# A change to a kernel

A Trainium2 kernel in raw Bass. Each change is traced through the code before it is run; then its result is given, and at the end why.

## The inputs

From the reference program:

~~~python
kernel_name = 'mk_conv_preact_d4_conv_nchw128_r2_4c5b57'
~~~

The reference program's inputs, by name, type and shape:

~~~text
x: float32 [16, 64, 32, 32]
L0_conv_W_in: float32 [128, 64]
L0_conv_conv_w: float32 [64, 1, 4]
L0_conv_conv_b: float32 [64]
L0_conv_W_xproj: float32 [8, 64]
L0_conv_W_dt: float32 [64, 4]
L0_conv_b_dt: float32 [64]
L0_conv_A_log: float32 [64, 2]
L0_conv_D_param: float32 [64]
L0_conv_W_out: float32 [64, 64]
L0_conv_ln_g: float32 [64]
L0_conv_ln_b: float32 [64]
L1_conv_gamma: float32 [64]
L1_conv_beta: float32 [64]
L1_conv_w_lbp: float32 [64, 64, 3, 3]
L1_conv_w_1x1: float32 [64, 64, 1, 1]
L1_conv_b_1x1: float32 [64]
L2_conv_w1: float32 [32, 64]
L2_conv_b1: float32 [32]
L2_conv_a1: float32 []
L2_conv_w2: float32 [32, 64]
L2_conv_b2: float32 [32]
L2_conv_a2: float32 []
L2_conv_wa: float32 [64, 64]
L2_conv_ba: float32 [64]
L2_conv_aa: float32 []
L3_conv_theta_s: float32 [64, 2]
L3_conv_w_dw: float32 [64]
L3_conv_w_pw: float32 [64, 64]
~~~

## The kernel

This version passes the check below. Parts that the changes do not touch are left out, as marked.

~~~python
import numpy as np
import concourse.bass as bass
from concourse import mybir
from concourse.alu_op_type import AluOpType as ALU
from contextlib import ExitStack
F32 = mybir.dt.float32
F32R = mybir.dt.float32r
BF16 = mybir.dt.bfloat16
ACT = mybir.ActivationFunctionType
AX = mybir.AxisListType
P = 128
IMAGES, C, HH, WW = 16, 64, 32, 32
L = HH * WW
HALF = L // 2
PAIRS = IMAGES // 2
# ... lines 16 to 19 left out
CHUNKS = L // P
PW = WW + 2
EPS = 1e-5
# ... lines 23 to 40 left out
    def link(self, ins):
        self.k += 1
        ins.then_inc(self.sem, 1)
        self.eng.wait_ge(self.sem, self.base + self.k)
# ... lines 45 to 51 left out
def need(eng, sem, value):
    if not (isinstance(value, int) and value <= 0):
        eng.wait_ge(sem, value)
# ... lines 55 to 58 left out
def build(nc, x, pack, out):
    with ExitStack() as ctx:
        def sb(name, shape, dt=F32):
            return ctx.enter_context(nc.sbuf_tensor(name, shape, dt))
        X = sb("X", [P, PAIRS, L])
        W = sb("W", [P, NPACK])
        RA = sb("RA", [P, PAIRS, L])
        RB = sb("RB", [P, 2 * PAIRS * L])
        R = sb("R", [P, 12 * L], F32R)
        WS = sb("WS", [P, 2, 9, P], F32R)
# ... lines 69 to 73 left out
        PS = ctx.enter_context(nc.psum_tensor("PS", [P, 8, HALF], F32))
        def mat(name, w=P):
            return W[:, OFF[name]:OFF[name] + w]
        def col(name, n=P):
            return W[0:n, OFF[name]:OFF[name] + 1]
        def bank(n):
            return PS[:, n, :]
# ... lines 81 to 86 left out
        def half(t, p, h):
            if isinstance(p, int):
                return t[:, p, h * HALF:(h + 1) * HALF]
            return t[:, bass.ds(p, 1), h * HALF:(h + 1) * HALF].rearrange("p a n -> p (a n)")
        at = [0]
# ... lines 92 to 102 left out
        MV = small(PAIRS, 2)
        GS = small(PAIRS, 2)
        SQ = small(PAIRS)
        VAR = small(PAIRS)
        MHALF = small(PAIRS)
        SC = small(PAIRS)
        SH = small(PAIRS)
        SB = small(PAIRS)
        TB = small(PAIRS)
        BM = small(2, PAIRS)
# ... lines 113 to 119 left out
        MX = small(2, CHUNKS, 2)
# ... lines 121 to 125 left out
        TMP = RB[:, PAIRS * L:2 * PAIRS * L]
# ... lines 127 to 140 left out
        LBP = TMP[:, 4 * L:4 * L + 9 * P]
        def padded(n):
            return R[:, n * PW * PW:(n + 1) * PW * PW].rearrange("p (a c) -> p a c", a=PW)
        UH, UL = [padded(0), padded(1)], [padded(2), padded(3)]
        UF = [TMP[:, b * L:(b + 1) * L] for b in range(2)]
        GF = [TMP[:, (2 + b) * L:(3 + b) * L] for b in range(2)]
        YF = [TMP[:, (4 + b) * L:(5 + b) * L] for b in range(2)]
        def inner(u):
# ... lines 149 to 166 stand in the diff
        CG = 16
        D = RB[:, 0:PAIRS * L].rearrange("p (c g) -> p c g", c=C)
        AM = [[RB[:, PAIRS * L + (2 * n + a) * CG * P:PAIRS * L + (2 * n + a + 1) * CG * P]
               .rearrange("p (c m) -> p c m", c=CG) for a in range(2)] for n in range(2)]
        D1 = [EX[:, i * HALF:(i + 1) * HALF] for i in range(2)]
        HATV, HATW = [EX[:, i * HALF:(i + 1) * HALF].rearrange("p (c y) -> p c y", c=CG) for i in (2, 3)]
        E = RA.rearrange("p b n -> p (b n)").rearrange("p (x g c) -> p x g c", g=4, c=C)
        S3 = RB[:, 0:PAIRS * L].rearrange("p (b n) -> p b n", b=PAIRS)
        names = """packed lbp_in zero_done exp_a wdt_mm setup_done dve_step act_step pool_step
            stat_ready group_mm var_ready pow_done coef_ready
# ... lines 177 to 190 left out
        def transposed_out(copy, n):
            q, xb = divmod(n, 8)
            src = bank(n % 4).rearrange("p (x a c) -> p x a c", x=4, a=2)
# ... lines 194 to 197 left out
        def back_out(copy, n):
            q, xb = divmod(n, 8)
            src = bank(n % 4).rearrange("p (x b y) -> p x b y", x=4, b=4)
            dst = S3[:, 4 * q:4 * q + 4, :].rearrange("p b (y x) -> p x b y", x=WW)[:, 4 * xb:4 * xb + 4]
            return copy(dst, src)
        @block.sync
        def _(sp):
            sp.dma_start(W[:, :], pack[:, 0:NPACK]).then_inc(s["packed"], 16)
            sp.dma_start(LBP, pack[:, NPACK:NPACK + 9 * P]).then_inc(s["lbp_in"], 16)
            for p in range(PAIRS):
# ... lines 208 to 216 stand in the diff
                            for r in places[e]:
                                k = 2 * e + par
                                sp.dma_start(stack(b, par, e)[r:r + CR, :].bitcast(F32),
                                             src[k * CR:(k + 1) * CR, :].bitcast(F32))\
                                    .then_inc(s["stack_in"], 16)
            for q in range(3):
                stacked(q, q)
            with sp.Fori(1, 3) as k:
                for c in range(3):
                    stacked(3 * k + c, c)
            sp.wait_ge(s["stack_in"], 16 * NMOVES * (PAIRS + 1))
            for p in range(PAIRS):
                sp.wait_ge(s["res_done"], 2 * p + 2)
                sp.dma_start(od[:, p, :], X[:, p, :]).then_inc(s["stored"], 16)
            sp.wait_ge(s["stored"], 16 * PAIRS)
        @block.vector
# ... lines 233 to 254 stand in the diff
                return v.bn_stats(BST[:, bass.ds(p, 1), h, :].rearrange("p a k -> p (a k)"), half(X, p, h))
            link(v.memset(MHALF, -0.5))
            link(v.memset(EPSC, EPS))
            link(v.memset(ONE, 1.0))
            v.wait_ge(s["packed"], 16)
            link(v.tensor_copy(IB[:, :], mat("ident")))
            for par in range(2):
                q = slice(par * C, (par + 1) * C)
                o = slice(OFF["wout"] + par * C, OFF["wout"] + (par + 1) * C)
                link(v.tensor_reduce(MEANO[q], W[q, o], AX.X, ALU.add))
                link(v.tensor_scalar(MEANO[q], MEANO[q], 1.0 / C, None, ALU.mult))
# ... lines 266 to 276 left out
            v.tensor_scalar(ANEG, AEXP, -1.0, None, ALU.mult).then_inc(s["setup_done"], 1)
# ... lines 278 to 314 left out
            def scan(p, h):
# ... lines 316 to 318 left out
                for j in range(STATE):
                    first = 0.0 if h == 0 else tB[0][j][:, HALF - 1:HALF]
# ... lines 321 to 334 left out
            def norm(p, h):
                n = 2 * p + h
                v.wait_ge(s["r_done"], n + 1)
                v.tensor_tensor(tR[h], bank(5), tR[h], ALU.mult).then_inc(s["o_read"], 1)
# ... lines 339 to 346 left out
            def turn(p, h, lead=True, lag=True):
# ... lines 348 to 372 left out
            mean, msq, b0, b1 = MV[:, :, 0], MV[:, :, 1], BM[:, 0, :], BM[:, 1, :]
# ... lines 374 to 381 left out
            v.tensor_reduce(BS, BM, AX.X, ALU.add).then_inc(s["stat_ready"], 1)
            v.wait_ge(s["group_mm"], 3)
# ... lines 384 to 386 left out
            v.tensor_scalar(BT[:, 3:4], BT[:, 3:4], EPS, None, ALU.add).then_inc(s["var_ready"], 1)
            v.wait_ge(s["pow_done"], 3)
            link(v.tensor_tensor(BT[:, 5:6], BT[:, 4:5], col("gamma"), ALU.mult))
            link(v.tensor_tensor(BT[:, 6:7], BT[:, 5:6], BT[:, 0:1], ALU.mult))
            link(v.tensor_tensor(BT[:, 6:7], col("beta"), BT[:, 6:7], ALU.subtract))
            link(v.tensor_scalar(SB, SC, BT[:, 5:6], None, ALU.mult))
            v.tensor_scalar(TB, SH, BT[:, 5:6], BT[:, 6:7], ALU.mult, ALU.add).then_inc(s["coef_ready"], 1)
            v.wait_ge(s["coef_ready"], 3)
            def low(p, b):
                v.wait_ge(s["uh_done"], p + 1)
# ... lines 397 to 414 stand in the diff
                    i = stats(p, h)
                return i
# ... lines 417 to 439 stand in the diff
                need(v, s["lo_done"], 2 * q + h - 1)
                v.scalar_tensor_tensor(EF[h], ER[h], OMA, EQ[h], ALU.mult, ALU.add).then_inc(s["zf_done"], 1)
            def biased(q, c):
                v.wait_ge(s["asm_mm"], 2 * q + c + 1)
                ba = mat("ba").unsqueeze(1).to_broadcast([P, CHUNKS // 2, P])
                v.tensor_tensor(VT.rearrange("p (c m) -> p c m", c=CHUNKS // 2),
                                bank(6 + c).rearrange("p (c m) -> p c m", c=CHUNKS // 2),
                                ba, ALU.add).then_inc(s["asm_read"], 1)
            def values(q, b, c):
                v.wait_ge(s["asm_read"], 2 * q + c + 1)
                vh = V[b][:, c * 4:c * 4 + 4, :].rearrange("p c m -> p (c m)")
                v.tensor_scalar(vh, VT, 0.0, col("aa"), ALU.min, ALU.mult).then_inc(s["v_part"], 1)
# ... lines 452 to 463 stand in the diff
                link(v.tensor_reduce(MXX[:, par], MX[:, par], AX.X, ALU.max))
                link(v.tensor_copy(MB[:, par, :, 0], MXX[:, par]))
                v.tensor_tensor(MB[:, par, :, 1], MXX[:, par], MB[:, par, :, 0], ALU.subtract)\
                    .then_inc(s["m_ready"], 1)
            def scaled(p, h):
                v.wait_ge(s["acc_read"], 2 * p + h + 1)
                v.wait_ge(s["rec_done"], 2 * p + h + 1)
                link(v.tensor_tensor(OT[h], OT[h], RC[:, h * HALF:(h + 1) * HALF], ALU.mult))
            def residual(p, h):
                v.tensor_tensor(half(X, p, h), OT[h], half(X, p, h), ALU.add).then_inc(s["x2_done"], 1)
# ... lines 474 to 483 stand in the diff
                            biased(p + 1, n - 7)
                        if n in (7, 9):
                            values(p + 1, (b + 1) % 3, n // 9)
                        if n == 12:
                            both_parts(p + 1, 0)
                    if lag:
                        if n in (5, 6):
                            scaled(p - 1, n - 5)
                            residual(p - 1, n - 5)
                        if n in (10, 11):
# ... lines 494 to 511 stand in the diff
                    attend(3 * k + c + 1, (c + 1) % 3)
                ch.leave(2)
            attend(PAIRS - 1, 1, lead=False)
            for h in range(2):
                scaled(PAIRS - 1, h)
# ... lines 517 to 523 stand in the diff
            def hats(g):
                if g >= 2:
                    v.wait_ge(s["s2_mm"], (g - 1) * CG // 4)
                for a, th in ((0, "thy"), (1, "thx")):
                    tv = mat(th, C)[:, g * CG:(g + 1) * CG].unsqueeze(2).to_broadcast([P, CG, WW])
                    link(v.tensor_tensor(HATV, grid, tv, ALU.add))
                    link(v.tensor_scalar(HATW, HATV, -1.0, 1.0, ALU.mult, ALU.add))
                    link(v.scalar_tensor_tensor(HATW, HATV, 1.0, HATW, ALU.add, ALU.min))
                    for q in range(4):
                        r = slice(32 * q, 32 * q + 32)
# ... lines 534 to 540 left out
            for n in range(16):
                v.wait_ge(s["s1_mm"], n + 1)
                need(v, s["s2_mm"], n - 1)
                v.tensor_copy(D1[n % 2], bank(n % 2)).then_inc(s["s1_copied"], 1)
# ... lines 545 to 549 left out
            with v.Fori(0, PAIRS // 2) as k:
                for j in range(4):
                    v.wait_ge(s["pw_mm"], 4 * k + j + 1)
                    v.tensor_tensor(half(X, 2 * k + j // 2, j % 2), bank(4 + j),
                                    half(X, 2 * k + j // 2, j % 2), ALU.add).then_inc(s["res_done"], 1)
        @block.scalar
        def _(a):
# ... lines 557 to 571 left out
            def soft(p, h):
# ... lines 573 to 575 left out
                act(tE[h], bank(0), ACT.Abs, bias=col("bdt")).then_inc(s["dta_read"], 1)
                need(a, s["da_done"], n - 1)
                need(a, s["dtx_done"], n - 1)
                act(tM[h], bank(0), ACT.Relu, bias=col("bdt")).then_inc(s["dt_read"], 1)
# ... lines 580 to 595 left out
            def square(p, h):
# ... lines 597 to 599 left out
                act(tQ[h], bank(5), ACT.Square).then_inc(s["sq_done"], 1)
# ... lines 601 to 606 left out
            def turn(p, h, lead=True, lag=True):
# ... lines 608 to 628 left out
            turn(PAIRS - 1, 0, lead=False)
            turn(PAIRS - 1, 1, lead=False)
            square(PAIRS - 1, 1)
            inverse_sd(PAIRS - 1, 1)
            def high(p, b):
                a.wait_ge(s["u_ready"], p + 1)
                need(a, s["conv_mm"], 2 * p - 2)
                act(inner(UH[b]), UF[b].rearrange("p (y x) -> p y x", y=HH), ACT.Copy)\
                    .then_inc(s["uh_done"], 1)
# ... lines 638 to 647 stand in the diff
                act(EQ[h], bank(6 + h), ACT.Identity, bias=AB, scale=col("a12"))
                act(ER[h], bank(6 + h), ACT.Relu, bias=col("b12")).then_inc(s["z_read"], 1)
            def high_z(q, h):
# ... lines 651 to 657 stand in the diff
                if par == 0:
                    need(a, s["pv_done"], 2 * (CHUNKS * p + j - SLOTS + 1))
                    need(a, s["add_done"], 6 * p + (-2, -2, -1, 0, 1, 1, 2, 3)[j])
                for h in range(2):
                    a.wait_ge(s["t_mm"], 32 * p + 2 * n + h + 1)
                    act(slot[:, h * HALF:(h + 1) * HALF], bank(4 + h), ACT.Exp).then_inc(s["p_ready"], 1)
            def max_rows(q, b, par):
                for h in range(2):
                    a.wait_ge(s["mrow_mm"], 4 * q + 2 * par + h + 1)
                    act(stack(b, par, 0)[96:98, h * HALF:(h + 1) * HALF], PS[96:98, 6 + h, :],
                        ACT.Copy).then_inc(s["m_copied"], 1)
            def product_out(p, h):
                a.wait_ge(s["pv_done"], 2 * CHUNKS * p + 2 * CHUNKS - 1 + h)
                if isinstance(p, int) and p == PAIRS - 1:
                    a.wait_ge(s["x2_done"], 2 * p + h - 1)
                act(OT[h], bank(h), ACT.Copy).then_inc(s["acc_read"], 1)
            def inverse(p, h):
# ... lines 675 to 677 left out
                act(RC[:, q], bank(6 + h), ACT.Ln).then_inc(s["sum_read"], 1)
                a.wait_ge(s["sum_read"], n + 1)
                act(RC[:, q], RC[:, q], ACT.Exp, scale=-1.0).then_inc(s["rec_done"], 1)
            def attend(p, b, lead=True, lag=True):
                for n in range(2 * CHUNKS):
                    probs(p, n)
                    if n == 0:
                        max_rows(p, b, 1)
                    if n in (1, 2) and lead:
                        parts(p + 2, n - 1)
                    if n in (2, 3) and lag:
                        product_out(p - 1, n - 2)
                    if n in (3, 4) and lead:
                        high_z(p + 2, n - 3)
                    if n in (4, 5) and lag:
                        inverse(p - 1, n - 4)
# ... lines 694 to 699 stand in the diff
                    high_z(q, h)
            max_rows(0, 0, 0)
            attend(0, 0, lag=False)
            with a.Fori(0, 2) as k:
                for c in range(3):
                    attend(3 * k + c + 1, (c + 1) % 3)
            attend(PAIRS - 1, 1, lead=False)
            for h in range(2):
# ... lines 708 to 714 stand in the diff
            def copy(o, i):
                return act(o, i, ACT.Copy)
            for n in range(0, 16, 2):
                a.wait_ge(s["tr_mm"], n + 1)
                transposed_out(copy, n).then_inc(s["tr_act"], 1)
            for n in range(16):
                a.wait_ge(s["s2_mm"], n + 1)
                act(E[:, :, :, 4 * n:4 * n + 4].rearrange("p x g c -> p c g x"),
                    bank(2 + n % 2).rearrange("p (c g x) -> p c g x", c=4, g=4), ACT.Copy)\
                    .then_inc(s["s2_copied"], 1)
            for n in range(0, 16, 2):
                a.wait_ge(s["bk_mm"], n + 1)
                back_out(copy, n).then_inc(s["bk_act"], 1)
        @block.gpsimd
# ... lines 729 to 740 stand in the diff
            for p in range(PAIRS):
                need(g, s["xz_mm"], p - 1)
                g.tensor_scalar(G[p % 2], X[:, p, :], SC[:, p:p + 1], SH[:, p:p + 1], ALU.mult, ALU.add)\
                    .then_inc(s["g_ready"], 1)
                g.wait_ge(s["g_ready"], p + 1)
                g.tensor_scalar(X[:, p, :], X[:, p, :], col("lnb"), None, ALU.add).then_inc(s["xb_done"], 1)
            def soft(p, h):
# ... lines 748 to 751 left out
                g.tensor_tensor(tM[h], tM[h], tE[h], ALU.subtract).then_inc(s["dt_done"], 1)
                g.wait_ge(s["dt_done"], n + 1)
                g.tensor_tensor(tU[h], tM[h], half(XS, p, h), ALU.mult).then_inc(s["dtx_done"], 1)
            def output(p, h):
# ... lines 756 to 759 left out
                g.tensor_tensor(tY[h], tY[h], half(ZS, p, h), ALU.mult).then_inc(s["y_done"], 1)
# ... lines 761 to 765 left out
            with g.Fori(1, PAIRS) as p:
# ... lines 767 to 770 left out
                output(p, 0)
                ch.leave(PAIRS - 1)
            output(PAIRS - 1, 1)
# ... lines 774 to 789 stand in the diff
                g.tensor_scalar(GB[q % 3], X[:, m, :], SC[:, m:m + 1], SH[:, m:m + 1], ALU.mult, ALU.add)\
                    .then_inc(s["gb_ready"], 1)
            def low_z(q):
                for h in range(2):
                    g.wait_ge(s["hi_done"], 2 * q + h + 1)
# ... lines 795 to 801 stand in the diff
                    g.wait_ge(s["p_ready"], 32 * p + 2 * LAST[j] + 2)
                    if j % 4 == 1:
                        need(g, s["sum_mm"], 2 * p)
                    for par in range(2):
                        first = PT[(j - 1) % SLOTS][par] if j % 4 == 1 else SA[grp][par]
                        i = g.tensor_tensor(SA[grp][par], first, PT[j % SLOTS][par], ALU.add)
                    i.then_inc(s["add_done"], 1)
# ... lines 809 to 837 stand in the diff
               W[0:2 * RANK, OFF["dtr"]:OFF["dtr"] + P]).then_inc(s["wdt_mm"], 1)
            group(0)
            t.wait_ge(s["coef_ready"], 1)
            def project(p, b):
# ... lines 842 to 844 left out
                for w, o in (("winx", 0), ("winz", 2)):
                    for h in range(2):
                        i = mm(bank(4 * b + o + h), mat(w), G[b][:, h * HALF:(h + 1) * HALF])
# ... lines 848 to 856 left out
            def dt(p, h):
                n = 2 * p + h
                need(t, s["dt_read"], n)
                mm(bank(0), WDT[:, :], half(XS, p, h)).then_inc(s["dt_mm"], 1)
# ... lines 861 to 866 left out
            def project_out(p, h):
# ... lines 868 to 870 left out
                mm(bank(5), mat("wout"), tY[h]).then_inc(s["o_mm"], 1)
            def variance(p, h):
# ... lines 873 to 875 left out
                mm(bank(6), mat("mean64"), tQ[h]).then_inc(s["v_mm"], 1)
            def turn(p, h, lead=True, lag=True):
# ... lines 878 to 890 left out
            turn(0, 0, lag=False)
            turn(0, 1)
            with t.Fori(1, PAIRS - 1) as p:
                turn(p, 0)
                turn(p, 1)
            turn(PAIRS - 1, 0, lead=False)
            turn(PAIRS - 1, 1, lead=False)
            project_out(PAIRS - 1, 1)
            variance(PAIRS - 1, 1)
# ... lines 900 to 948 stand in the diff
                    at = h * HALF + c * P
                    i = mm(PS[:, 6 + h, c * P:(c + 1) * P], GB[b][:, at:at + P], mat("wa"))
                i.then_inc(s["asm_mm"], 1)
            def rows(q, b, n, h):
                par, tile = divmod(n, CHUNKS)
                if n == 0 and h == 0:
                    t.wait_ge(s["stack_in"], 16 * NMOVES * q + 16 * NMOVES)
                need(t, s["s_read"], 32 * q + 2 * n + h - 1)
                mm(bank(2 + h), stack(b, par, 0)[0:96, tile * P:(tile + 1) * P],
                   stack(b, par, 1)[0:96, h * HALF:(h + 1) * HALF]).then_inc(s["s_mm"], 1)
            def max_rows(q, par):
                if par == 0:
                    t.wait_ge(s["asm_read"], 2 * q + 2)
                t.wait_ge(s["m_ready"], 2 * q + par + 1)
                for h in range(2):
                    if par:
                        t.wait_ge(s["m_copied"], 4 * q + h + 1)
                    for c in range(4):
                        i = mm(PS[96:98, 6 + h, c * P:(c + 1) * P], MB[:, par, 4 * h + c, :], IB[:, :])
                    i.then_inc(s["mrow_mm"], 1)
            def scores(p, b, n):
# ... lines 970 to 972 left out
                for h in range(2):
                    need(t, s["p_ready"], 32 * p + 2 * n + h - 1)
                    mm(bank(4 + h), stack(b, par, 1)[0:98, j * P:(j + 1) * P],
                       stack(b, par, 0)[0:98, h * HALF:(h + 1) * HALF]).then_inc(s["t_mm"], 1)
# ... lines 977 to 987 left out
            def sums(p, h):
                if h == 0:
                    t.wait_ge(s["add_done"], 6 * p + 6)
                if isinstance(p, int) and p == PAIRS - 1:
                    t.wait_ge(s["sum_read"], 2 * p)
                elif isinstance(p, int) and p == PAIRS - 2:
                    t.wait_ge(s["m_copied"], 4 * PAIRS)
                else:
                    t.wait_ge(s["z_read"], 2 * p + 7 + h)
                for grp in range(2):
                    for par in range(2):
                        i = mm(PS[par * C:(par + 1) * C, 6 + h, :], mat("ones", C),
                               SA[grp][par][:, h * HALF:(h + 1) * HALF], start=(grp == 0), stop=(grp == 1))
# ... lines 1001 to 1007 stand in the diff
                        rows(p + 1, (b + 1) % 3, n, 0)
                    if n >= 4:
                        products(p, b, n // 2 - 2, n % 2)
                    elif lag:
                        tail(p - 1, (b + 2) % 3, n)
                    if n == 0:
                        max_rows(p, 1)
                    if n in (1, 2) and lead:
                        operands(p + 2, (b + 2) % 3, n - 1)
                    if n in (4, 5) and lag:
# ... lines 1018 to 1038 stand in the diff
            attend(PAIRS - 1, 1, lead=False)
            for n in range(4):
# ... lines 1041 to 1048 stand in the diff
                    t.wait_ge(s["g3_act"], 2 * q + 2)
                    t.wait_ge(s["g3_pool"], 2 * q + 2)
                if n >= 4:
                    t.wait_ge(s["tr_dve" if n % 2 else "tr_act"], (n - 4) // 2 + 1)
                for c in range(4):
                    xx = 4 * xb + c
                    src = G3[:, 4 * q:4 * q + 4, :].rearrange("p b (y x) -> p x (b y)", x=WW)[:, xx]
                    i = t.transpose(PS[:, n % 4, c * P:(c + 1) * P], src, mat("ident"))
# ... lines 1057 to 1081 left out
            for n in range(16):
# ... lines 1083 to 1085 left out
                for c in range(4):
                    xx = 4 * xb + c
                    src = E[:, xx, 2 * q:2 * q + 2, :].rearrange("p a c -> p (a c)")
# ... lines 1089 to 1092 left out
            for j in range(4):
                mm(bank(4 + j), mat("wpw"), half(S3, j // 2, j % 2)).then_inc(s["pw_mm"], 1)
            with t.Fori(1, PAIRS // 2) as k:
                for j in range(4):
                    t.wait_ge(s["res_done"], 4 * k + j - 3)
                    mm(bank(4 + j), mat("wpw"), half(S3, 2 * k + j // 2, j % 2)).then_inc(s["pw_mm"], 1)
# ... lines 1099 to 1101 left out
        for par in range(2):
# ... lines 1103 to 1117 left out
        e, par = divmod(k, 2)
# ... lines 1119 to 1121 left out
    for par in range(2):
# ... lines 1123 to 1129 left out
    for name, key in (("cb", "L0_conv_conv_b"), ("bdt", "L0_conv_b_dt"), ("dpar", "L0_conv_D_param"),
                      ("lng", "L0_conv_ln_g"), ("lnb", "L0_conv_ln_b"), ("gamma", "L1_conv_gamma"),
                      ("beta", "L1_conv_beta"), ("b11", "L1_conv_b_1x1"), ("wdw", "L3_conv_w_dw")):
# ... lines 1133 to 1146 left out
def kernel(**inputs):
# ... lines 1148 to 1152 left out
    args = [nc.dram_tensor(n, a.shape, F32, kind="ExternalInput").ap() for n, a in arrays.items()]
    args.append(nc.dram_tensor("out", arrays["x"].shape, F32, kind="ExternalOutput").ap())
    build(nc, *args)
    return run_bass_kernel_spmd(nc, [arrays], core_ids=[0]).results[0]["out"]
~~~

## The check

Each version is built for the chip and then run in the instruction-level simulator with its race detector on. The run must end, and the outputs must be finite and agree with the reference within bounds. A version can fail by a data race, a semaphore race, a deadlock, NaN or inf, wrong values, a read of memory that it has not written, or a refusal by the build. The simulator fills memory that was never written with NaN and refuses most reads of bytes that still belong to an earlier tile.

## Change 1, to the kernel above

~~~diff
--- before.py
+++ after.py
@@ -149,18 +149,24 @@
             return u[:, 1:HH + 1, 1:WW + 1]
         def stack(b, par, e):
             k = 2 * par + e
-            return R[:, (4 * b + k) * L:(4 * b + k + 1) * L]
+            k += 4 * ((b + 2) % 3)
+            return R[:, k * L:(k + 1) * L]
         G3 = RA
         SLOTS = 4
         PT = [[RB[:, (2 * n + par) * L:(2 * n + par + 1) * L] for par in range(2)] for n in range(SLOTS)]
         SA = [[RB[:, (8 + 2 * g + par) * L:(9 + 2 * g + par) * L] for par in range(2)] for g in range(2)]
         V = [v.rearrange("p (c m) -> p c m", c=CHUNKS)
-             for v in (RB[:, 12 * L:13 * L], RB[:, 13 * L:14 * L], RA[:, 4, :])]
+             for v in (RA[:, 4, :], RB[:, 12 * L:13 * L], RB[:, 13 * L:14 * L])]
         GB = [RB[:, 14 * L:15 * L], RA[:, 5, :], RA[:, 6, :]]
         RC = RB[:, 15 * L:16 * L]
         OT = [RA[:, 7, 0:HALF], RA[:, 7, HALF:L]]
         EQ, ER, EF, (VT, _) = [[RA[:, i, h * HALF:(h + 1) * HALF] for h in range(2)] for i in range(4)]
-        ZH, ZL = [WS[:, i, :, :].rearrange("p a b -> p (a b)")[:, 0:L] for i in range(2)]
+        ZEARLY = [R[:, i * L:(i + 1) * L] for i in (5, 6)]
+        ZLATE = [WS[:, i, :, :].rearrange("p a b -> p (a b)")[:, 0:L] for i in range(2)]
+        def parts_of(q):
+            return ZEARLY if isinstance(q, int) and q < 2 else ZLATE
+        PER = 27
+        FILLS = {(6, 1): 10, (7, 0): 11, (7, 1): 11}
         STEPS = [(0, 0), (1, 0), (0, 1), (1, 1)] + [(j, par) for j in range(2, CHUNKS) for par in range(2)]
         LAST = [2, 3] + list(range(5, 2 * CHUNKS, 2))
         NMOVES = 12
@@ -208,9 +214,14 @@
                 sp.dma_start(X[:, p, :], xd[:, p, :]).then_inc(x_in[p], 16)
             def stacked(q, b):
                 need(sp, s["t_mm"], 32 * q - 64)
+                if isinstance(q, int) and q == 1:
+                    sp.wait_ge(s["conv_mm"], 2 * PAIRS)
+                if isinstance(q, int) and q == 2:
+                    sp.wait_ge(s["stack_in"], 32 * NMOVES)
                 sp.wait_ge(s["hi_done"], 2 * q + 2)
-                for src, places in ((ZH, ((0, 32), (0, 64))), (ZL, ((64,), (32,)))):
-                    if src is ZL:
+                zh, zl = parts_of(q)
+                for src, places in ((zh, ((0, 32), (0, 64))), (zl, ((64,), (32,)))):
+                    if src is zl:
                         sp.wait_ge(s["lo_done"], 2 * q + 2)
                     for par in range(2):
                         for e in range(2):
@@ -233,22 +244,28 @@
         def _(v):
             ch = Chain(v, s["dve_step"])
             link = ch.link
-            def coefs(turn):
-                for p in range(PAIRS):
+            def coefs_stat(lo=0, hi=PAIRS):
+                for p in range(lo, hi):
                     i = v.bn_aggr(MV[:, p, :], BST[:, p, :, :].rearrange("p h k -> p (h k)"))
                 link(i)
-                mean, var = MV[:, :, 0], MV[:, :, 1]
-                link(v.tensor_tensor(SQ, mean, mean, ALU.mult))
-                v.tensor_tensor(var, var, SQ, ALU.add).then_inc(s["stat_ready"], 1)
-                v.wait_ge(s["group_mm"], turn + 1)
-                link(v.tensor_copy(GS.rearrange("p a b -> p (a b)"), PS[:, 7, 0:2 * PAIRS]))
-                link(v.tensor_tensor(SQ, GS[:, :, 0], GS[:, :, 0], ALU.mult))
-                link(v.tensor_tensor(VAR, GS[:, :, 1], SQ, ALU.subtract))
-                v.tensor_scalar(VAR, VAR, EPS, None, ALU.add).then_inc(s["var_ready"], 1)
-                v.wait_ge(s["pow_done"], turn + 1)
-                v.scalar_tensor_tensor(SH, GS[:, :, 0], -1.0, SC, ALU.mult, ALU.mult)\
+                mean, var = MV[:, lo:hi, 0], MV[:, lo:hi, 1]
+                link(v.tensor_tensor(SQ[:, lo:hi], mean, mean, ALU.mult))
+                v.tensor_tensor(var, var, SQ[:, lo:hi], ALU.add).then_inc(s["stat_ready"], 1)
+            def coefs_var(nth, lo=0, hi=PAIRS):
+                v.wait_ge(s["group_mm"], nth + 1)
+                link(v.tensor_copy(GS[:, lo:hi].rearrange("p a b -> p (a b)"), PS[:, 7, 0:2 * (hi - lo)]))
+                link(v.tensor_tensor(SQ[:, lo:hi], GS[:, lo:hi, 0], GS[:, lo:hi, 0], ALU.mult))
+                link(v.tensor_tensor(VAR[:, lo:hi], GS[:, lo:hi, 1], SQ[:, lo:hi], ALU.subtract))
+                v.tensor_scalar(VAR[:, lo:hi], VAR[:, lo:hi], EPS, None, ALU.add).then_inc(s["var_ready"], 1)
+            def coefs_shift(nth, lo=0, hi=PAIRS):
+                v.wait_ge(s["pow_done"], nth + 1)
+                v.scalar_tensor_tensor(SH[:, lo:hi], GS[:, lo:hi, 0], -1.0, SC[:, lo:hi], ALU.mult, ALU.mult)\
                     .then_inc(s["coef_ready"], 1)
-                v.wait_ge(s["coef_ready"], turn + 1)
+                v.wait_ge(s["coef_ready"], nth + 1)
+            def coefs(nth, lo=0, hi=PAIRS):
+                coefs_stat(lo, hi)
+                coefs_var(nth, lo, hi)
+                coefs_shift(nth, lo, hi)
             def stats(p, h):
                 if isinstance(p, int):
                     return v.bn_stats(BST[:, p, h, :], half(X, p, h))
@@ -397,18 +414,16 @@
                 need(v, s["conv_mm"], 2 * p - 2)
                 v.tensor_tensor(inner(UL[b]), UF[b].rearrange("p (y x) -> p y x", y=HH), inner(UH[b]),
                                 ALU.subtract).then_inc(s["ul_done"], 1)
-            def relu(p, b):
+            def relu(p, b, h):
                 v.wait_ge(s["g1_ready"], p + 1)
-                need(v, s["w1_mm"], 2 * p - 2)
-                for h in range(2):
-                    q = slice(h * HALF, (h + 1) * HALF)
-                    v.wait_ge(s["conv_mm"], 2 * p + h + 1)
-                    v.scalar_tensor_tensor(YF[b][:, q], bank(2 * b + h), 0.0, GF[b][:, q], ALU.max, ALU.add)\
-                        .then_inc(s["y1_done"], 1)
+                q = slice(h * HALF, (h + 1) * HALF)
+                v.wait_ge(s["conv_mm"], 2 * p + h + 1)
+                v.scalar_tensor_tensor(YF[b][:, q], bank(h), 0.0, GF[b][:, q], ALU.max, ALU.add)\
+                    .then_inc(s["y1_done"], 1)
             def add1(p, b):
                 for h in range(2):
                     v.wait_ge(s["w1_mm"], 2 * p + h + 1)
-                    v.scalar_tensor_tensor(half(X, p, h), bank(4 + 2 * b + h), col("b11"), half(X, p, h),
+                    v.scalar_tensor_tensor(half(X, p, h), bank(4 + h), col("b11"), half(X, p, h),
                                            ALU.add, ALU.add).then_inc(s["x1_done"], 1)
                 v.wait_ge(s["x1_done"], 2 * p + 2)
                 for h in range(2):
@@ -417,23 +432,10 @@
             def turn1(p, b, lead=True, lag=True):
                 if lead:
                     low(p + 1, 1 - b)
-                relu(p, b)
+                relu(p, b, 0)
+                relu(p, b, 1)
                 if lag:
                     return add1(p - 1, 1 - b)
-            low(0, 0)
-            turn1(0, 0, lag=False)
-            turn1(1, 1)
-            with v.Fori(1, PAIRS // 2 - 1) as k:
-                turn1(2 * k, 0)
-                turn1(2 * k + 1, 1)
-            turn1(PAIRS - 2, 0)
-            turn1(PAIRS - 1, 1, lead=False)
-            link(add1(PAIRS - 1, 1))
-            coefs(3)
-            for b in range(3):
-                for par in range(2):
-                    i = v.memset(stack(b, par, 1)[96:98, :].bitcast(F32), -1.0)
-            i.then_inc(s["minus_done"], 1)
             def operands(q, h):
                 v.wait_ge(s["z_read"], 2 * q + h + 1)
                 need(v, s["hi_done"], 2 * q + h - 1)
@@ -452,12 +454,11 @@
                 v.wait_ge(s["v_part"], 2 * q + c + 1)
                 v.scalar_tensor_tensor(vh, VT, 0.0, vh, ALU.max, ALU.add).then_inc(s["v_done"], 1)
                 v.wait_ge(s["v_done"], 2 * q + c + 1)
-            def maxima(q, n):
+            def maximum(q, n, h):
                 par, tile = divmod(n, CHUNKS)
-                for h in range(2):
-                    v.wait_ge(s["s_mm"], 32 * q + 2 * n + h + 1)
-                    v.tensor_reduce(MX[:, par, tile, h:h + 1], bank(2 + h), AX.X, ALU.max)\
-                        .then_inc(s["s_read"], 1)
+                v.wait_ge(s["s_mm"], 32 * q + 2 * n + h + 1)
+                v.tensor_reduce(MX[:, par, tile, h:h + 1], bank(2 + h), AX.X, ALU.max)\
+                    .then_inc(s["s_read"], 1)
             def both_parts(q, par):
                 v.wait_ge(s["s_read"], 32 * q + 16 * par + 16)
                 need(v, s["mrow_mm"], 4 * q - 2 + 2 * par)
@@ -474,10 +475,13 @@
             def end_stats(p, h):
                 v.wait_ge(s["x2_done"], 2 * p + h + 1)
                 return stats(p, h)
-            def attend(p, b, lead=True, lag=True):
+            def attend(p, b, lead=True, lag=True, extra={}):
                 for n in range(2 * CHUNKS):
+                    if n in extra:
+                        extra[n]()
                     if lead:
-                        maxima(p + 1, n)
+                        for h in range(2):
+                            maximum(p + 1, n, h)
                         if n in (2, 3):
                             operands(p + 2, n - 2)
                         if n in (7, 8):
@@ -494,18 +498,44 @@
                             end_stats(p - 1, n - 10)
                 if lead:
                     both_parts(p + 1, 1)
-            for q in range(2):
-                for h in range(2):
-                    operands(q, h)
+            for par in range(2):
+                i = v.memset(stack(0, par, 1)[96:98, :].bitcast(F32), -1.0)
+            i.then_inc(s["minus_done"], 1)
+            low(0, 0)
+            turn1(0, 0, lag=False)
+            with v.Fori(0, 2) as k:
+                turn1(2 * k + 1, 1)
+                turn1(2 * k + 2, 0)
+            coefs(3, 0, 3)
+            low(6, 0)
+            relu(5, 1, 0)
+            for h in range(2):
+                operands(0, h)
+            relu(5, 1, 1)
+            add1(4, 0)
+            low(7, 1)
             for c in range(2):
                 biased(0, c)
                 values(0, 0, c)
-            for n in range(2 * CHUNKS):
-                maxima(0, n)
-                if n == 12:
-                    both_parts(0, 0)
-            both_parts(0, 1)
-            attend(0, 0, lag=False)
+            relu(6, 0, 0)
+            for h in range(2):
+                operands(1, h)
+            at = 0
+            for p, h in ((6, 1), (7, 0), (7, 1)):
+                for n in range(at, at + FILLS[p, h]):
+                    maximum(0, *divmod(n, 2))
+                    if n == 17:
+                        both_parts(0, 0)
+                at += FILLS[p, h]
+                if h == 1 and p == 7:
+                    both_parts(0, 1)
+                relu(p, p % 2, h)
+                if p == 6:
+                    add1(5, 1)
+            add1(6, 0)
+            link(add1(7, 1))
+            attend(0, 0, lag=False, extra={9: lambda: coefs_stat(3, PAIRS), 11: lambda: coefs_var(4, 3, PAIRS),
+                                           14: lambda: coefs_shift(4, 3, PAIRS)})
             with v.Fori(0, 2) as k:
                 ch.enter(k, 3 * 6)
                 for c in range(3):
@@ -517,7 +547,7 @@
                 residual(PAIRS - 1, h)
                 i = end_stats(PAIRS - 1, h)
             link(i)
-            coefs(4)
+            coefs(5)
             v.memset(RB[:, PAIRS * L:PAIRS * L + 2 * CG * P], 0.0).then_inc(s["am_zero"], 1)
             v.wait_ge(s["am_zero"], 2)
             grid = mat("grid", WW).unsqueeze(1).to_broadcast([P, CG, WW])
@@ -638,10 +668,9 @@
             a.wait_ge(s["zero_done"], 1)
             high(0, 0)
             high(1, 1)
-            with a.Fori(1, PAIRS // 2) as k:
+            with a.Fori(1, 3) as k:
                 high(2 * k, 0)
                 high(2 * k + 1, 1)
-            a.wait_ge(s["coef_ready"], 4)
             def parts(q, h):
                 a.wait_ge(s["z_mm"], 2 * q + h + 1)
                 need(a, s["zf_done"], 2 * q + h - 1)
@@ -651,7 +680,7 @@
                 if h == 0:
                     need(a, s["stack_in"], 16 * NMOVES * q)
                 a.wait_ge(s["zf_done"], 2 * q + h + 1)
-                act(ZH[:, h * HALF:(h + 1) * HALF], EF[h], ACT.Copy).then_inc(s["hi_done"], 1)
+                act(parts_of(q)[0][:, h * HALF:(h + 1) * HALF], EF[h], ACT.Copy).then_inc(s["hi_done"], 1)
             def probs(p, n):
                 j, par = STEPS[n]
                 slot = PT[j % SLOTS][par]
@@ -694,6 +723,7 @@
                     if n == 15 and lead:
                         max_rows(p + 1, (b + 1) % 3, 0)
             for q in range(2):
+                high(6 + q, q)
                 for h in range(2):
                     parts(q, h)
                 for h in range(2):
@@ -708,7 +738,7 @@
                 product_out(PAIRS - 1, h)
             for h in range(2):
                 inverse(PAIRS - 1, h)
-            a.wait_ge(s["coef_ready"], 5)
+            a.wait_ge(s["coef_ready"], 6)
             for p in (0, 1, 4, 5):
                 act(G3[:, p, :], X[:, p, :], ACT.Identity, bias=SH[:, p:p + 1], scale=SC[:, p:p + 1])\
                     .then_inc(s["g3_act"], 1)
@@ -729,12 +759,13 @@
         def _(g):
             ch = Chain(g, s["pool_step"])
             link = ch.link
-            def power(turn):
-                g.wait_ge(s["var_ready"], turn + 1)
-                if turn == 2:
+            def power(nth, lo=0, hi=PAIRS):
+                g.wait_ge(s["var_ready"], nth + 1)
+                if nth == 2:
                     g.tensor_tensor(BT[:, 4:5], BT[:, 3:4], MHALF[:, 0:1], ALU.pow).then_inc(s["pow_done"], 1)
                 else:
-                    g.tensor_tensor(SC, VAR, MHALF, ALU.pow).then_inc(s["pow_done"], 1)
+                    g.tensor_tensor(SC[:, lo:hi], VAR[:, lo:hi], MHALF[:, lo:hi], ALU.pow)\
+                        .then_inc(s["pow_done"], 1)
             g.memset(R[:, 0:4 * PW * PW].bitcast(F32), 0.0).then_inc(s["zero_done"], 1)
             power(0)
             g.wait_ge(s["coef_ready"], 1)
@@ -774,16 +805,17 @@
             power(1)
             power(2)
             g.wait_ge(s["coef_ready"], 3)
-            for p in range(PAIRS):
-                b = p % 2
+            def u1(p):
                 need(g, s["ul_done"], p - 1)
-                g.tensor_scalar(UF[b], X[:, p, :], SB[:, p:p + 1], TB[:, p:p + 1], ALU.mult, ALU.add)\
+                g.tensor_scalar(UF[p % 2], X[:, p, :], SB[:, p:p + 1], TB[:, p:p + 1], ALU.mult, ALU.add)\
                     .then_inc(s["u_ready"], 1)
+            def g1(p):
                 need(g, s["y1_done"], 2 * p - 2)
-                g.tensor_scalar(GF[b], X[:, p, :], SC[:, p:p + 1], SH[:, p:p + 1], ALU.mult, ALU.add)\
+                g.tensor_scalar(GF[p % 2], X[:, p, :], SC[:, p:p + 1], SH[:, p:p + 1], ALU.mult, ALU.add)\
                     .then_inc(s["g1_ready"], 1)
-            power(3)
-            g.wait_ge(s["coef_ready"], 4)
+            for p in range(7):
+                u1(p)
+                g1(p)
             def normed(q):
                 need(g, s["asm_mm"], 2 * q - 4)
                 m = min(q, PAIRS - 1)
@@ -795,7 +827,8 @@
                     if h == 0:
                         need(g, s["stack_in"], 16 * NMOVES * q)
                     cols = slice(h * HALF, (h + 1) * HALF)
-                    g.tensor_tensor(ZL[:, cols], EF[h], ZH[:, cols], ALU.subtract).then_inc(s["lo_done"], 1)
+                    zh, zl = parts_of(q)
+                    g.tensor_tensor(zl[:, cols], EF[h], zh[:, cols], ALU.subtract).then_inc(s["lo_done"], 1)
             def sums(p):
                 for j in (1, 2, 3, 5, 6, 7):
                     grp = j // 4
@@ -809,29 +842,45 @@
                     g.wait_ge(s["add_done"], 6 * p + (0, 1, 2, 3, 0, 4, 5, 6)[j])
                     if j == 3 and p < PAIRS - 1:
                         low_z(p + 2)
+                    if j == 3 and p == 0:
+                        power(4, 3, PAIRS)
+                    if j == 5 and p == 0:
+                        g.wait_ge(s["coef_ready"], 5)
+                        normed(3)
+            power(3, 0, 3)
+            g.wait_ge(s["coef_ready"], 4)
             for q in range(3):
                 normed(q)
-            for q in range(2):
-                low_z(q)
+            u1(7)
+            low_z(0)
+            g1(7)
+            low_z(1)
+            g.wait_ge(s["lo_done"], 4)
+            g.wait_ge(s["conv_mm"], 2 * PAIRS)
+            for b in (1, 2):
+                for par in range(2):
+                    g.memset(stack(b, par, 1)[96:98, :].bitcast(F32), -1.0).then_inc(s["minus_done"], 1)
+                    g.wait_ge(s["minus_done"], 2 * b + par)
+            g.wait_ge(s["y1_done"], 2 * PAIRS)
             for p in range(PAIRS):
-                if p < PAIRS - 2:
+                if 0 < p < PAIRS - 2:
                     normed(p + 3)
                 sums(p)
-            power(4)
+            power(5)
             g.memset(RB[:, PAIRS * L + 2 * CG * P:2 * PAIRS * L], 0.0).then_inc(s["am_zero"], 1)
-            g.wait_ge(s["coef_ready"], 5)
+            g.wait_ge(s["coef_ready"], 6)
             for p in (2, 3, 6, 7):
                 g.tensor_scalar(G3[:, p, :], X[:, p, :], SC[:, p:p + 1], SH[:, p:p + 1], ALU.mult, ALU.add)\
                     .then_inc(s["g3_pool"], 1)
         @block.tensor
         def _(t):
             mm = t.matmul
-            def group(turn):
-                t.wait_ge(s["stat_ready"], turn + 1)
-                if turn == 2:
+            def group(nth, lo=0, hi=PAIRS):
+                t.wait_ge(s["stat_ready"], nth + 1)
+                if nth == 2:
                     i = mm(PS[:, 7, 0:2], mat("batch"), BS)
                 else:
-                    i = mm(PS[:, 7, 0:2 * PAIRS], mat("pairs"), MV.rearrange("p a b -> p (a b)"))
+                    i = mm(PS[:, 7, 0:2 * (hi - lo)], mat("pairs"), MV[:, lo:hi].rearrange("p a b -> p (a b)"))
                 i.then_inc(s["group_mm"], 1)
             t.wait_ge(s["packed"], 16)
             mm(PS[:, 6, 0:P], W[0:2 * RANK, OFF["dtl"]:OFF["dtl"] + P],
@@ -900,49 +949,40 @@
             group(1)
             group(2)
             t.wait_ge(s["coef_ready"], 3)
-            def conv(p, b, h):
+            def conv(p, b, h, extra={}):
                 if h == 0:
                     t.wait_ge(s["uh_done"], p + 1)
                     t.wait_ge(s["ul_done"], p + 1)
-                need(t, s["y1_done"], 2 * p + h - 3)
+                need(t, s["y1_done"], 2 * p + h - 1)
                 rows = HH // 2
-                for n, (w, u) in enumerate(((0, UH), (0, UL), (1, UH))):
-                    for tap in range(9):
-                        y, xx = divmod(tap, 3)
-                        i = mm(PS[:, 2 * b + h, :].rearrange("p (y x) -> p y x", y=rows), WS[:, w, tap, :],
-                               u[b][:, h * rows + y:h * rows + y + rows, xx:xx + WW],
-                               start=(n == 0 and tap == 0), stop=(n == 2 and tap == 8))
+                for n in range(PER):
+                    w, u = ((0, UH), (0, UL), (1, UH))[n // 9]
+                    y, xx = divmod(n % 9, 3)
+                    for step in extra.get(n, ()):
+                        step()
+                    i = mm(bank(h).rearrange("p (y x) -> p y x", y=rows), WS[:, w, n % 9, :],
+                           u[b][:, h * rows + y:h * rows + y + rows, xx:xx + WW], start=(n == 0), stop=(n == PER - 1))
                 i.then_inc(s["conv_mm"], 1)
-            def pointwise(p, b, h):
-                t.wait_ge(s["y1_done"], 2 * p + h + 1)
-                mm(bank(4 + 2 * b + h), mat("w11"), YF[b][:, h * HALF:(h + 1) * HALF]).then_inc(s["w1_mm"], 1)
-            def turn1(p, b, lag=True):
-                conv(p, b, 0)
-                conv(p, b, 1)
+            def pointwise(p, b, h, ahead=True):
+                t.wait_ge(s["y1_done"], 2 * p + 3 if ahead else 2 * p + h + 1)
+                mm(bank(4 + h), mat("w11"), YF[b][:, h * HALF:(h + 1) * HALF]).then_inc(s["w1_mm"], 1)
+            def turn1(p, b, lag=True, extra=({}, {})):
+                conv(p, b, 0, extra[0])
+                conv(p, b, 1, extra[1])
                 if lag:
                     pointwise(p - 1, 1 - b, 0)
                     pointwise(p - 1, 1 - b, 1)
-            turn1(0, 0, lag=False)
-            turn1(1, 1)
-            with t.Fori(1, PAIRS // 2) as k:
-                turn1(2 * k, 0)
-                turn1(2 * k + 1, 1)
-            pointwise(PAIRS - 1, 1, 0)
-            pointwise(PAIRS - 1, 1, 1)
-            group(3)
-            t.wait_ge(s["coef_ready"], 4)
-            t.wait_ge(s["minus_done"], 1)
             def operands(q, b, h):
                 if h == 0:
                     t.wait_ge(s["gb_ready"], q + 1)
                     if isinstance(q, int) and q < 2:
-                        need(t, s["z_read"], 2 * q)
+                        need(t, s["asm_read"], 2 * q)
                     else:
                         t.wait_ge(s["m_copied"], 4 * q - 4)
                 mm(bank(6 + h), mat("e12"), GB[b][:, h * HALF:(h + 1) * HALF]).then_inc(s["z_mm"], 1)
             def values(q, b, h):
                 if isinstance(q, int) and q < 2:
-                    t.wait_ge(s["z_read"], 2 * q + 3 + h)
+                    t.wait_ge(s["z_read"], 4 * q + 1 + h)
                 else:
                     t.wait_ge(s["sum_read"], 2 * q - 3 + h)
                 for c in range(CHUNKS // 2):
@@ -1001,7 +1041,7 @@
                 i.then_inc(s["sum_mm"], 1)
             def tail(p, b, n):
                 products(p, b, CHUNKS - 2 + n // 2, n % 2)
-            def attend(p, b, lead=True, lag=True):
+            def attend(p, b, lead=True, lag=True, first=False):
                 for n in range(2 * CHUNKS):
                     scores(p, b, n)
                     if lead:
@@ -1018,21 +1058,40 @@
                         sums(p - 1, n - 4)
                     if n in (6, 7) and lead:
                         values(p + 1, (b + 1) % 3, n - 6)
+                    if n == 10 and first:
+                        t.wait_ge(s["asm_read"], 4)
+                        group(4, 3, PAIRS)
                     if n == 14 and lead:
                         max_rows(p + 1, 0)
                     if lead:
                         rows(p + 1, (b + 1) % 3, n, 1)
-            for q in range(2):
-                for h in range(2):
-                    operands(q, q, h)
+            turn1(0, 0, lag=False)
+            with t.Fori(0, 2) as k:
+                turn1(2 * k + 1, 1)
+                turn1(2 * k + 2, 0)
+            turn1(5, 1, extra=({18: [lambda: group(3, 0, 3)]},
+                               {18: [lambda: t.wait_ge(s["coef_ready"], 4), lambda: operands(0, 0, 0)],
+                                20: [lambda: operands(0, 0, 1)]}))
             for h in range(2):
                 values(0, 0, h)
-            for n in range(2 * CHUNKS):
+            extras, at = {(6, 0): {4: [lambda: operands(1, 1, 0)], 6: [lambda: operands(1, 1, 1)]}}, 0
+            for key, n in FILLS.items():
+                extras[key] = {}
+                for j in range(n):
+                    extras[key].setdefault(j * PER // n, []).append(lambda m=at + j: rows(0, 0, *divmod(m, 2)))
+                at += n
+            extras[7, 1].setdefault(22, []).extend([lambda: t.wait_ge(s["z_read"], 4), lambda: max_rows(0, 0)])
+            turn1(6, 0, extra=(extras[6, 0], extras[6, 1]))
+            conv(7, 1, 0, extras[7, 0])
+            conv(7, 1, 1, extras[7, 1])
+            for p in (6, 7):
                 for h in range(2):
-                    rows(0, 0, n, h)
-                if n == 14:
-                    max_rows(0, 0)
-            attend(0, 0, lag=False)
+                    if p == 7:
+                        t.wait_ge(s["x1_done"], 13 + h)
+                    pointwise(p, p % 2, h, p == 6)
+            t.wait_ge(s["minus_done"], 1)
+            attend(0, 0, lag=False, first=True)
+            t.wait_ge(s["minus_done"], 5)
             with t.Fori(0, 2) as k:
                 for c in range(3):
                     attend(3 * k + c + 1, (c + 1) % 3)
@@ -1041,8 +1100,8 @@
                 tail(PAIRS - 1, 1, n)
             for h in range(2):
                 sums(PAIRS - 1, h)
-            group(4)
-            t.wait_ge(s["coef_ready"], 5)
+            group(5)
+            t.wait_ge(s["coef_ready"], 6)
             for n in range(16):
                 q, xb = divmod(n, 8)
                 if xb == 0:
~~~

### Trace

1. The hunks, in order.
 - `stack` is rotated by `4 * ((b + 2) % 3)`. The `V` order changes. `ZEARLY` (R slots 5 and 6) joins `ZLATE` (WS). `FILLS` is new.
 - Sync `stacked`: waits on `conv_mm` and `stack_in` for q = 1 and 2, and takes its source from `parts_of(q)`.
 - Vector: `coefs` is split over pair ranges. `relu` is per half on bank(h), and `add1` reads bank(4+h). The `memset` of the -1 rows now covers stack(0) only. The conv tail is interleaved with `operands`, `biased` and `maximum`.
 - Scalar: `high(6)` and `high(7)` move into the q loop; `high_z` uses `parts_of`; the last `coef_ready` is 6.
 - Pool: `power` takes ranges. `u1` and `g1` are split. Stack(1) and stack(2) get their -1 rows here, on `minus_done`. `normed(3)` moves into `sums(0)`.
 - Tensor: conv uses banks 0 and 1, with extra steps inside the accumulation. `operands` and `values` waits change. `group(3, 0, 3)` and `group(4, 3, PAIRS)` appear.

2. R layout, with L = 1024. `padded(0..3)` ends at 4*34*34 = 4624, so it fills slots 0..3 and half of slot 4. `stack(0)` is slots 8..11, `stack(1)` 0..3, `stack(2)` 4..7. `ZEARLY` is slots 5 and 6. So stack(0) is clear of the conv operands, stack(1) lies over the padded images, and stack(2) lies over padded slot 4 and over both ZEARLY buffers.

3. Do conv banks collide? `conv(p, b, h)` writes bank(h) after `y1_done` 2p+h-1, which is the count once relu(p-1, h) has read it. For p=5, h=0 that is 9, relu(4,0). `pointwise(p)` writes bank 4+h after `y1_done` 2p+3, that is relu(p+1,0), which Vector issues after add1(p-1). Pair 7 waits `x1_done` 13+h instead, add1(6). `rows` uses banks 2 and 3, now free of conv. Closed.

4. Does the early statistics chain hang? Vector after the loop has done add1(0..3), so BST 0..2 exist. `coefs(3, 0, 3)` raises `stat_ready` 4, and PE meets it at conv(5,0), n=18. Pool reaches `power(3, 0, 3)` after g1(6), which needs `y1_done` 10, relu(4,1), already issued. `coef_ready` 4 then precedes `operands(0,0,0)` in conv(5,1). SC and SH columns 0..2 change only after Pool's g1(0..6), and g1(7) reads column 7. It closes without a cycle.

5. Interleave for pair q=0. ACT: high(6), parts(0), high_z(0), high(7). `z_mm` 1 and 2 come from conv(5,1), n=18 and 20; Vector's operands(0) raises `zf_done` 1 and 2. `values(0)` waits `z_read` 1+h, and biased(0) raises `asm_read` 2. That admits operands(1) in conv(6,0), n=4 and 6. Vector has low(7) before biased(0); it needs u1(7), which Pool issues after `normed(0..2)`. No cycle. Next, `FILLS` gives 10+11+11 = 32 rows on both engines. `both_parts(0,0)` comes at n=17, before `max_rows(0,0)` in conv(7,1). Closed.

6. `minus_done`: Vector increments once, before low(0). Pool increments four times, after `conv_mm` 16. Can PE's wait for 1 be met by Pool? Vector's increment precedes `ul_done`, then conv, then `conv_mm`, so it comes first on every schedule. Pool's waits 2, 3, 4, 5 follow its own increments. PE's final 5 is the total. Closed.

7. The Pool memset of the -1 rows: `g.memset(stack(b, par, 1)[96:98, :]...)` for b = 1, 2. The waits before it are `lo_done` 4 and `conv_mm` 16. For b=1 the slots are 1 and 3, rows 96 and 97; the padded readers are done by `conv_mm` 16, and stacked(1) writes only rows 0..95 there. For b=2, par=0 the slot is 2*0+1+4 = 5; for par=1 it is 7. Slot 5 is `ZEARLY[0]`. Who still reads ZEARLY[0]?

8. Readers of ZEARLY[0] for q=1: Pool's own `low_z(1)`, covered by `lo_done` 4, and Sync's `stacked(1)`. The latter reads `src[k * CR:(k + 1) * CR, :]` with k = 2*e + par up to 3. CR is defined in a left-out line. The places are 0, 32 and 64, and `rows` reads stack rows 0:96, so the pieces fill those rows only with CR = 32; k=3 then covers rows 96..127 of zh, all columns. Rows 96 and 97 are therefore both moved by DMA and overwritten by the memset.

9. Is there an order between them? `stacked(1)` itself starts behind `sp.wait_ge(s["conv_mm"], 2 * PAIRS)` and `hi_done` 4. Pool's memset starts behind the same `conv_mm` 16 and `lo_done` 4. Completion of the moves shows only in `stack_in` reaching 384. `sp.wait_ge(s["stack_in"], 32 * NMOVES)` for q=2 holds Sync's next writes, not Pool. Pool's last `stack_in` wait is in low_z(1), `need(g, s["stack_in"], 16 * NMOVES * q)` = 192, which covers q=0 only. The waits on `minus_done` between the memsets count Pool's own work. The Trainium skill states that a DMA's data is only known to have moved once its completion semaphore has its full count, and nothing here waits for that count. The two accesses are unordered.

10. Could the DMA happen to finish first? Only two short two-partition memsets stand before slot 5, while k=3 is among eight zh moves issued one after another and the skill gives about 2 µs of fixed cost for each DMA. The overlap is likely in time, and no semaphore orders it on any schedule. If the memset wins, -1 enters part of pair 1's scores.

11. Remaining places, briefly. `SA` (RB slots 8..11) overlies UF and GF; Pool waits `y1_done` 16, which follows low(7), high(7) and the GF reads. `V[1]` (RB 12) overlies YF[0]; Vector writes it after add1(6) has seen `w1_mm`. ZLATE in WS is written only after `t_mm` of attend(0), behind all conv matmuls. `group(4)` in bank 7 waits `asm_read` 4. All close.

12. Weighing: no build refusal or cycle shows in the printed lines. The certain fault is Pool's memset of slot 5, rows 96:98, against the DMA reads of ZEARLY[0] in `stacked(1)`. The race detector should report it; wrong values would be the second symptom. The forecast is a data race.

Verdict before the run: it fails with a data race (chance of passing: 4 in 100).

### Result

The version failed with a data race.

~~~text
PsumBankConflict: PSUM bank conflict (core 0): DVE READ(PS) and the earlier PE WRITE(PS) both use PSUM bank 4, partitions 0-31, and nothing orders them: the earlier instruction is PE instruction #650 and engine DVE is only synchronized with PE instructions through #648.
Prior Instruction I-4520 :  PE Matmult wait:S[m_copied]>=2 out=[dt.float32@PS_set+2048:[[4096, 128], [1, 512]]] in=[dt.float32r@R_set+8192:[[12288, 98], [1, 512]], dt.float32r@R_set+9216:[[12288, 98], [1, 128]]] start_tensor_calc=True stop_tensor_calc=True tile_size=(128, 128) tile_position=(0, 0)  update:S[t_mm]++1
Current Instruction I-914 : DVE TensorScalarPtr wait:S[w1_mm]>=15 out=[dt.float32@X_set+7168:[[8192, 128], [1, 512]]] in=[dt.float32@PS_set+2048:[[4096, 128], [1, 512]], dt.float32@W_set+2541:[[2546, 128], [1, 1]], dt.float32@X_set+7168:[[8192, 128], [1, 512]]] op0=AluOpType.add reverse0=False op1=AluOpType.add reverse1=False apply_transpose=False is_tensor_scalar_addr=False is_scalar_tensor_tensor=True is_tensor_tensor_scan=False negate_second_output=False  update:S[x1_done]++1
~~~

## Trying a fix

The message pairs Vector's `add1(7, 1)`, which waits `w1_mm` 2*7+0+1 = 15 and reads `bank(4)`, with PE's `scores(0, 0, 0)`, which writes `bank(4)`. That matmul's `need` on `p_ready` asks for -1, so nothing is waited for. Step 3 closed only the pointwise writers of these banks. Formerly `group(3)` and `coef_ready` 4 stood behind `link(add1(PAIRS - 1, 1))`; moving `group(3, 0, 3)` into `conv(5, 1, 0)` removed that order. PE must wait for `x1_done` 16 before `attend(0, 0)`, which covers bank 5 and the `relu` reads of banks 0 and 1 as well.

The message does not show the separate race of steps 7 to 10, likely because `CR` is left out. Pool needs `stack_in` 32 * `NMOVES` before overwriting slot 5.

~~~diff
--- before.py
+++ after.py
@@ -858,4 +858,5 @@
             g.wait_ge(s["lo_done"], 4)
             g.wait_ge(s["conv_mm"], 2 * PAIRS)
+            g.wait_ge(s["stack_in"], 32 * NMOVES)
             for b in (1, 2):
                 for par in range(2):
@@ -1091,4 +1092,5 @@
                     pointwise(p, p % 2, h, p == 6)
             t.wait_ge(s["minus_done"], 1)
+            t.wait_ge(s["x1_done"], 2 * PAIRS)
             attend(0, 0, lag=False, first=True)
             t.wait_ge(s["minus_done"], 5)
~~~

Eight pairs raise `x1_done` to 16, and Vector reaches the last increment without any product of `attend(0, 0)`, so PE's wait closes no cycle. `stacked(1)` needs `hi_done` 4, `lo_done` 4 and `conv_mm` 16, all raised before Pool's new wait; `stacked(2)` itself waits for 384, so later increments are ordered after the counted ones. The remaining risk is another fault in `attend(0, 0)` or a left-out line; a pass is more likely than not. Chance of passing: 77 in 100.

The patched version passed the check.

The run confirms both waits together; neither was tested alone, and the patched version was not run on a chip. PE's wait cures the bank fault and gives up PE's entry into `attend(0, 0)` beside `add1(7, 1)`. Slots 1 and 3 did not need Pool's wait, so it could stand before b=2. "likely because `CR` is left out" is false: the message reports one conflict, whatever is printed. "nothing is waited for" holds of `need` alone: `m_copied` 2 is waited for.

## Why change 1 failed

The rule is that two engines may not use one PSUM bank on the same 32-partition quadrant with nothing ordering them. It comes from the message, and the Trainium skill's PSUM page says the hardware does not arbitrate such accesses and reports an error. Before the change pair 7 used banks 6 and 7, besides the wait behind its last addition. A chip could also lose the pointwise result before it is added to X, so it could be harmed too.

The trace in hindsight. The outcome was forecast rightly, but by another cause: steps 7 to 9 decided it through the memset of slot 5, which the message does not name. Step 12 expected the race detector to report that memset; it reported the bank conflict instead.

Step 3 is false where it ends "Closed": it ordered `pointwise` but omitted `scores`, which reuses banks 4 and 5 with no wait for `x1_done` 15 or 16. Step 11's "All close" omits it as well.

Step 8 took CR = 32 by inference from the places 0, 32 and 64 and the rows 0:96, since its own line is left out, and step 9 builds on it. The other counts hold: stack(2) begins at slot 4, `NMOVES` is 12, and low_z(1) needs only 192. The patched version waits for `stack_in` 384 before the memsets, so it does not have that second fault; no run shows it being reported.

To carry over. When a phase-end block such as a statistics matmul moves earlier, list the accesses its waits covered, and check the first later access by another engine to the same PSUM bank and quadrant, including one in the next phase.
